# A change to a kernel

A Trainium2 kernel in Tile for eight cores. Each change is traced through the code before it is run; then its result is given, and at the end why.

## The inputs

From the reference program:

~~~python
kernel_name = 'mk_seq_preln_d1_jaxref_r8_6ce528'
_drawn_inputs = setup_float32
def setup_float32(seed: int=0):
    np.random.seed(seed)
    _w = jnp.asarray
    def _L0_attn_setup():
        import jax, jax.numpy as jnp
        import numpy as np
        key = jax.random.key(0)
        ks = jax.random.split(key, 5)
        B, S, D = (1, 512, 256)
        H, Dh = (16, 128)
        scale = 1.0 / np.sqrt(D).astype(np.float32)
        return {'x': jax.random.normal(ks[0], (B, S, D), dtype=jnp.float32), 'W_K': jax.random.normal(ks[1], (H, Dh, D), dtype=jnp.float32) * scale, 'W_Q': jax.random.normal(ks[2], (H, Dh, D), dtype=jnp.float32) * scale, 'W_V': jax.random.normal(ks[3], (H, Dh, D), dtype=jnp.float32) * scale, 'W_O': jax.random.normal(ks[4], (D, H * Dh), dtype=jnp.float32) * scale}
    _L0_attn_in = _L0_attn_setup()
    def _L0_ffn_setup():
        import jax, jax.numpy as jnp
        import numpy as np
        EPS = 1e-08
        def _quantize(w):
            gamma = jnp.mean(jnp.abs(w))
            return jnp.clip(jnp.round(w / (gamma + EPS)), -1.0, 1.0)
        def _bitlinear(x, w):
            return jnp.matmul(x, _quantize(w).T)
        key = jax.random.key(0)
        k1, k2, k3, k4 = jax.random.split(key, 4)
        d, h = (256, 704)
        x = jax.random.normal(k1, (4, 256, d), dtype=jnp.float32)
        w1 = jax.random.normal(k2, (h, d), dtype=jnp.float32)
        w2 = jax.random.normal(k3, (h, d), dtype=jnp.float32)
        w3 = jax.random.normal(k4, (d, h), dtype=jnp.float32)
        return {'x': x, 'w1': w1, 'w2': w2, 'w3': w3}
    _L0_ffn_in = _L0_ffn_setup()
    _d = {'L0_attn_x': _L0_attn_in['x'], 'L0_attn_W_K': _L0_attn_in['W_K'], 'L0_attn_W_Q': _L0_attn_in['W_Q'], 'L0_attn_W_V': _L0_attn_in['W_V'], 'L0_attn_W_O': _L0_attn_in['W_O'], 'L0_ffn_w1': _L0_ffn_in['w1'], 'L0_ffn_w2': _L0_ffn_in['w2'], 'L0_ffn_w3': _L0_ffn_in['w3']}
    _x0 = _d['L0_attn_x']
    _d['L0_attn_x'] = jax.random.normal(jax.random.fold_in(jax.random.key(0), 1), (4, 1024, 256), dtype=_x0.dtype)
    del _x0
    return _d
def setup_float32(seed=0):
    import zlib
    import numpy as np
    out = dict(_drawn_inputs(seed))
    spreads = {}
    factors = {}
    for name, (base, spread) in spreads.items():
        noise = np.random.default_rng([zlib.crc32(name.encode()), seed]).standard_normal(out[name].shape)
        drawn = base * np.exp(spread * noise) if base else spread * noise
        out[name] = jnp.asarray(drawn.astype(out[name].dtype))
    for name, factor in factors.items():
        out[name] = (out[name] * factor).astype(out[name].dtype)
    return out
def setup_inputs():
    return {k: jnp.asarray(v).astype(jnp.bfloat16) for k, v in setup_float32(0).items()}
~~~

## The kernel

This version passes the check below. Parts that the changes do not touch are left out, as marked.

~~~python
from concourse import mybir
import concourse.bass as bass
from concourse.libnrt import (
    PhysicalAddress,
    get_dma_mask_from_physical,
    logical_to_physical_core_id,
)
BF = mybir.dt.bfloat16
F32 = mybir.dt.float32
ACTF = mybir.ActivationFunctionType
OP = mybir.AluOpType
AX = mybir.AxisListType
POOL = mybir.EngineType.Pool
GROUP = [list(range(8))]
# ... lines 15 to 22 left out
def route(arm, rank):
    logical = arm.logical - arm.logical % 8 + rank
# ... lines 25 to 36 left out
class Plan:
# ... lines 38 to 42 left out
    def add(self, name, fn, pe=0.0, after=(), chain=(), psum=None, bufs=1):
        self.tasks.append((name, fn, pe, after, chain, psum, bufs))
    def ready(self, task):
        name, fn, pe, after, chain, psum, bufs = task
        if any(a not in self.done for a in after):
            return None
        at = max([self.done[a] for a in after], default=0.0)
# ... lines 50 to 52 left out
    def emit(self, task):
        name, fn, pe, after, chain, psum, bufs = task
        at = max(self.now, self.ready(task)) if pe else self.ready(task)
# ... lines 56 to 59 left out
        for step in chain:
# ... lines 61 to 63 left out
            first = at if first is None else first
            if len(step) > 1:
                picks.append(e)
        if psum:
            self.held[psum] = self.held[psum][bufs:] + [first + self.HOP] * bufs
        self.done[name] = at + self.HOP
        fn(*picks)
    def run(self):
        while self.tasks:
            best = None
            for task in sorted(self.tasks, key=lambda t: t[2] > 0):
                at = self.ready(task)
                if at is None:
# ... lines 77 to 80 left out
                if best is None or at < best[0] - 1e-9:
# ... lines 82 to 85 left out
def kernel(tc, ins, outs):
# ... lines 87 to 90 left out
    H = 8
# ... lines 92 to 96 left out
    SC = 1.0 / float(128.0) ** 0.5
    with (
        tc.sbuf_pool(name="const", bufs=1) as cp,
        tc.sbuf_pool(name="work", bufs=2) as wp,
        tc.sbuf_pool(name="probs", bufs=30) as pp,
        tc.psum_pool(name="ps_s", bufs=4) as ps_s,
        tc.psum_pool(name="ps_z", bufs=2) as ps_z,
        tc.psum_pool(name="ps_m", bufs=2) as ps_m,
    ):
        xs = cp.tile([128, 8, 256], BF, name="xs")
        xv = x[0].rearrange("(t p) d -> p t d", p=128)
        for i in range(4):
            eng = nc.sync if i % 2 == 0 else nc.scalar
            eng.dma_start(out=xs[:, 2 * i : 2 * i + 2, :], in_=xv[:, 2 * i : 2 * i + 2, :])
        wqT = cp.tile([128, 2, H * 128], BF, name="wqT")
        wkT = cp.tile([128, 2, H * 128], BF, name="wkT")
        wvT = cp.tile([128, 2, H * 128], BF, name="wvT")
        woT = cp.tile([128, H, 256], BF, name="woT")
        w1T = cp.tile([128, 2, HID], BF, name="w1T")
        w2T = cp.tile([128, 2, HID], BF, name="w2T")
        w3T = cp.tile([128, 6, 256], BF, name="w3T")
        for src, dst in ((wq, wqT), (wk, wkT), (wv, wvT)):
            nc.sync.dma_start(out=dst[:], in_=src.rearrange("h p d -> (h p) d"), transpose=True)
        nc.sync.dma_start(out=w1T[:], in_=w1[:, :], transpose=True)
        nc.sync.dma_start(out=w2T[:], in_=w2[:, :], transpose=True)
        nc.sync.dma_start(out=w3T[:, 0:5, :], in_=w3[:, 0:640], transpose=True)
        nc.sync.dma_start(out=w3T[:, 5, :], in_=w3[:, 576:704], transpose=True)
# ... lines 124 to 133 stand in the diff
        nc.gpsimd.affine_select(
            out=ident[:], in_=ident[:], pattern=[[-1, 128]], compare_op=OP.is_equal,
            fill=0.0, base=0, channel_multiplier=1,
        )
        tri = cp.tile([128, 2, 128], BF, name="tri")
        nc.gpsimd.memset(tri[:], 1.0)
        nc.gpsimd.affine_select(
            out=tri[:], in_=tri[:], pattern=[[0, 2], [1, 128]], compare_op=OP.is_ge, fill=0.0, base=0,
            channel_multiplier=-1,
        )
        ones_f = cp.tile([128, 128], F32, name="ones_f")
        nc.vector.memset(ones_f[:], 1.0)
        epsc = cp.tile([128, 1], F32, name="epsc")
        nc.vector.memset(epsc[:], 1e-5)
        mhalf = cp.tile([128, 2], F32, name="mhalf")
        nc.vector.memset(mhalf[:], -0.5)
        warm = cp.tile([128, 512], BF, name="warm")
        nc.vector.memset(warm[:], 0.5)
        qk = cp.tile([128, H, 2, 1024], BF, name="qk")
        V = cp.tile([128, 8, H, 130], BF, name="V")
# ... lines 154 to 162 stand in the diff
                nc.tensor.matmul(p[:], warm[:, 0:128], warm[:], start=True, stop=True)
        late = []
        def stats_of(a):
            st = wp.tile([128, 6], F32, name="st", tag="st", bufs=8)
            nc.vector.bn_stats(st[:], a)
            return st[:]
        def stats(src, dst):
            sts = [wp.tile([128, 6], F32, name="st", tag="st", bufs=8) for _ in src]
            for st, a in zip(sts, src):
                nc.vector.bn_stats(st[:], a)
            for st, b in zip(sts, dst):
                nc.vector.bn_aggr(b, st[:])
        def normalize(dst, src, mv, rs):
            nc.vector.tensor_scalar(
                out=dst, in0=src, scalar1=mv[:, 0:1], scalar2=rs, op0=OP.subtract, op1=OP.mult
            )
        mv1 = cp.tile([128, 8, 2], F32, name="mv1")
        ve1 = cp.tile([128, 8], F32, name="ve1")
        rs1 = cp.tile([128, 8], F32, name="rs1")
        nb1 = cp.tile([128, 8], F32, name="nb1")
        def ln_stats(i):
            ts = range(2 * i, 2 * i + 2)
            stats([xs[:, t, :] for t in ts], [mv1[:, t, :] for t in ts])
        def ln_pow(i):
            sl = slice(2 * i, 2 * i + 2)
            nc.vector.tensor_scalar(out=ve1[:, sl], in0=mv1[:, sl, 1], scalar1=1e-5, scalar2=None, op0=OP.add)
            nc.gpsimd.tensor_tensor(out=rs1[:, sl], in0=ve1[:, sl], in1=mhalf[:], op=OP.pow)
        def ln_sqrt(i):
            sl = slice(2 * i, 2 * i + 2)
            nc.scalar.activation(ve1[:, sl], mv1[:, sl, 1], ACTF.Sqrt, bias=epsc[:])
        def ln_rec(i):
            sl = slice(2 * i, 2 * i + 2)
            nc.vector.reciprocal(rs1[:, sl], ve1[:, sl])
        def ln_apply(i):
            t = 2 * i + 1
            if i >= 2:
                for t in (2 * i, 2 * i + 1):
                    normalize(xh[:, t, :], xs[:, t, :], mv1[:, t, :], rs1[:, t : t + 1])
                return
            nc.vector.scalar_tensor_tensor(
                out=nb1[:, t : t + 1], in0=mv1[:, t, 0:1], scalar=-1.0, in1=rs1[:, t : t + 1], op0=OP.mult,
                op1=OP.mult,
            )
            nc.scalar.activation(
                xh[:, t, :], xs[:, t, :], ACTF.Identity, scale=rs1[:, t : t + 1], bias=nb1[:, t : t + 1]
            )
            t = 2 * i
            normalize(xh[:, t, :], xs[:, t, :], mv1[:, t, :], rs1[:, t : t + 1])
        def ln_transpose(i, eng="dve"):
            pt = ps_m.tile([128, 2, 2, 128], BF, name="pt", tag="m")
            for t in range(2):
                for c in range(2):
                    nc.tensor.transpose(pt[:, c, t, :], xh[:, 2 * i + t, c * 128 : c * 128 + 128], ident[:])
            evac(eng, xT[:, :, 256 * i : 256 * i + 256].rearrange("p c (t q) -> p c t q", t=2), pt[:])
        def evac(eng, o, i):
            if eng == "act":
                nc.scalar.copy(o, i)
            else:
                nc.vector.tensor_copy(o, i)
# ... lines 222 to 231 left out
        def proj_qk(h, w, half, eng):
            ts, hs = slice(512 * half, 512 * half + 512), slice(h * 128, h * 128 + 128)
# ... lines 234 to 236 left out
            else:
                p = ps_s.tile([128, 512], F32, name="p", tag="s")
                for c in range(2):
                    nc.tensor.matmul(p[:], (wqT, wkT)[w][:, c, hs], xT[:, c, ts], start=c == 0, stop=c == 1)
            evac(eng, qk[:, h, w, ts], p[:])
            if (h, w, half) == PAR_AT:
                par_pe.append(nc.tensor.partition_id() % 2)
        PAR_AT = (3, 0, 0)
        def proj_v(t, g, eng):
            p = ps_s.tile([128, 512], F32, name="p", tag="s")
# ... lines 247 to 251 left out
            evac(eng, V[:, t, g * 4 : g * 4 + 4, 0:128], p[:].rearrange("p (h e) -> p h e", h=4))
        rz = cp.tile([128, 4, H, 2, 1], F32, name="rz")
        zTs = [cp.tile([128, H, 256], BF, name=f"zT{c}") for c in range(4)]
        where = {}
        znorm = {}
        def scores(c, h, g, eng=None):
            q0, j0 = c * 256, 2 * g
            w = 384 if g == c else 512
            s = ps_s.tile([128, 512], F32, name="s", tag="s")
            e = pp.tile([128, 512], BF, name="e", tag="e")
            for i in range(2):
                skip = 128 if g == c and i else 0
                nc.tensor.matmul(
                    s[:, 256 * i : 256 * i + 256 - skip],
                    qk[:, h, 1, (j0 + i) * 128 : (j0 + i) * 128 + 128],
                    qk[:, h, 0, q0 + skip : q0 + 256], start=True, stop=True,
                )
                where[c, h, j0 + i] = (e, 256 * i, q0 + skip)
            nc.scalar.activation(e[:, 0:w], s[:, 0:w], ACTF.Exp, scale=SC)
            if g == c:
                d = e[:].rearrange("p (i q) -> p i q", i=2)[:, :, 0:128]
                if eng == "pool":
                    nc.gpsimd.affine_select(
                        out=d, in_=d, pattern=[[0, 2], [1, 128]], compare_op=OP.is_ge, fill=0.0, base=0,
                        channel_multiplier=-1,
                    )
                else:
                    nc.vector.tensor_tensor(out=d, in0=d, in1=tri[:], op=OP.mult)
        def values(c, h):
            q0 = c * 256
            if h % 2 == 0:
                znorm[c, h // 2] = wp.tile([128, 2, 2, 128], BF, name="zn", tag="zn", bufs=3)
            zn = znorm[c, h // 2]
            z = ps_z.tile([128, 2, 130], F32, name="z", tag="z")
            for t in range(2):
                n = 2 * c + t + 1
                for j in range(n):
                    e, off, qs = where[c, h, j]
                    o = off + q0 + t * 128 - qs
                    nc.tensor.matmul(
                        z[:, t, 0:129], e[:, o : o + 128], V[:, j, h, 0:129], start=j == 0, stop=j == n - 1
                    )
            nc.vector.reciprocal(rz[:, c, h, :, :], z[:, :, 128:129])
            nc.vector.tensor_tensor(
# ... lines 296 to 331 stand in the diff
        th = cp.tile([128, 2, 3], F32, name="th")
        junk = cp.tile([128, 6 * 256], BF, name="junk")
        def quant_scale(i, eng):
            v = (wviews[0], wviews[1], wviews[2][:, 0:1280], wviews[2][64:128, 1280:1536])[i]
            p, n = v.shape
            acc = sums[128 - p : 128, i : i + 1]
            if eng == "act":
                nc.scalar.activation(junk[128 - p : 128, 0:n], v, ACTF.Abs, accum_out=acc)
            else:
                nc.vector.reduce_sum(out=acc, in_=v, axis=AX.X, apply_absolute_value=True)
        def quant_join():
            nc.vector.tensor_tensor(out=sums[:, 2:3], in0=sums[:, 2:3], in1=sums[:, 3:4], op=OP.add)
        def quant_total():
            tot = ps_m.tile([128, 3], F32, name="tot", tag="m")
            nc.tensor.matmul(tot[:], ones_f[:], sums[:, 0:3], start=True, stop=True)
            for i, sgn in enumerate((0.5, -0.5)):
                nc.vector.tensor_scalar(
                    out=th[:, i, :], in0=tot[:], scalar1=sgn / (HID * 256.0), scalar2=sgn * 1e-8,
                    op0=OP.mult, op1=OP.add,
                )
        low = [cp.tile([128, 6 * 256], BF, name=f"low{i}") for i in range(3)]
        def quant_low(i):
            v = wviews[i]
            nc.vector.tensor_scalar(
                out=low[i][:, 0 : v.shape[1]], in0=v, scalar1=th[:, 1, i : i + 1], scalar2=None, op0=OP.is_lt
            )
        def quant_high(i):
            v = wviews[i]
            nc.vector.tensor_scalar(out=v, in0=v, scalar1=th[:, 0, i : i + 1], scalar2=None, op0=OP.is_gt)
        def quant_sub(i, k, eng):
            v = wviews[i]
            n = v.shape[1] // 2
            sl = slice(k * n, k * n + n)
            (nc.gpsimd if eng == "pool" else nc.vector).tensor_tensor(
                out=v[:, sl], in0=v[:, sl], in1=low[i][:, sl], op=OP.subtract
# ... lines 367 to 373 stand in the diff
            stats([x1[:]], [mv[:]])
            ve = wp.tile([128, 1], F32, name="ve", tag="ve")
            nc.vector.tensor_scalar(out=ve[:], in0=mv[:, 1:2], scalar1=1e-5, scalar2=None, op0=OP.add)
            nc.gpsimd.tensor_tensor(out=rs[:], in0=ve[:], in1=mhalf[:, 0:1], op=OP.pow)
            ff[c] = [x1, mv, rs]
        def ffn_norm(c):
            x1, mv, rs = ff[c]
            xn = wp.tile([128, 256], BF, name="xn", tag="xn")
            normalize(xn[:], x1[:], mv, rs[:])
            ff[c] = [x1, xn]
        def ffn_flip(c):
            xn = ff[c][1]
            pt = ps_m.tile([128, 2, 128], BF, name="pt2", tag="m")
            for d in range(2):
                nc.tensor.transpose(pt[:, d, :], xn[:, d * 128 : d * 128 + 128], ident[:])
            xnT = wp.tile([128, 2, 128], BF, name="xnT", tag="xnT")
            nc.vector.tensor_copy(xnT[:], pt[:])
            ff[c].append(xnT)
        def ffn_up(c, half):
            ffn_mm(c, half)
# ... lines 394 to 411 stand in the diff
            ups[c, half] = hp[1]
        ups = {}
        def ffn_gate(c, half):
            hid, sg = ff[c][3:5]
# ... lines 416 to 436 stand in the diff
        okall = cp.tile([128, 8, 1], F32, name="okall")
        badi = cp.tile([1, 1], mybir.dt.int32, name="badi")
        def count_fine():
            v = rz[:].rearrange("p c h t o -> p (c h t o)")
            nc.vector.tensor_scalar(out=fine[:], in0=v, scalar1=1e-12, scalar2=None, op0=OP.is_ge)
            nc.vector.scalar_tensor_tensor(
                out=fine[:], in0=v, scalar=1e12, in1=fine[:], op0=OP.is_le, op1=OP.mult
            )
            nc.vector.reduce_sum(out=okc[:], in_=fine[:], axis=AX.X)
        def count_bad():
            tot = ps_m.tile([128, 8], F32, name="okt", tag="m")
            nc.tensor.matmul(tot[:], ones_f[:], okall[:].rearrange("p r o -> p (r o)"), start=True, stop=True)
            got = cp.tile([1, 1], F32, name="got")
            nc.vector.reduce_sum(out=got[:], in_=tot[0:1, :], axis=AX.X)
            nc.vector.tensor_scalar(
                out=badi[:], in0=got[:], scalar1=-1.0, scalar2=8.0 * 128 * 64, op0=OP.mult, op1=OP.add
            )
        def exact(h, t):
            n = 128 * (t + 1)
            sc = wp.tile([128, 1024], F32, name="sc", tag="sc", bufs=1)
            for k in range(0, n, 512):
                m = min(n, k + 512)
                s = ps_s.tile([128, 512], F32, name="s", tag="s")
                nc.tensor.matmul(
                    s[:, 0 : m - k], qk[:, h, 0, t * 128 : t * 128 + 128], qk[:, h, 1, k:m], start=True, stop=True
                )
                nc.vector.tensor_copy(sc[:, k:m], s[:, 0 : m - k])
            nc.gpsimd.affine_select(
                out=sc[:, n - 128 : n], in_=sc[:, n - 128 : n], pattern=[[-1, 128]],
                compare_op=OP.is_ge, fill=-1e10, base=0, channel_multiplier=1,
            )
            top = wp.tile([128, 1], F32, name="top", tag="top")
            nc.vector.reduce_max(out=top[:], in_=sc[:, 0:n], axis=AX.X)
            nc.vector.tensor_scalar(out=top[:], in0=top[:], scalar1=-SC, scalar2=None, op0=OP.mult)
            e = wp.tile([128, 1024], BF, name="ex", tag="ex", bufs=1)
            nc.scalar.activation(e[:, 0:n], sc[:, 0:n], ACTF.Exp, scale=SC, bias=top[:])
            eT = wp.tile([128, 1024], BF, name="eT", tag="eT", bufs=1)
            z = ps_z.tile([128, 2, 130], F32, name="z", tag="z")
            for j in range(t + 1):
                pt = ps_m.tile([128, 128], BF, name="pe", tag="m")
                nc.tensor.transpose(pt[:], e[:, j * 128 : j * 128 + 128], ident[:])
                nc.vector.tensor_copy(eT[:, j * 128 : j * 128 + 128], pt[:])
            for j in range(t + 1):
                nc.tensor.matmul(
                    z[:, 0, 0:129], eT[:, j * 128 : j * 128 + 128], V[:, j, h, 0:129], start=j == 0, stop=j == t
                )
            nc.vector.reciprocal(top[:], z[:, 0, 128:129])
            zn = wp.tile([128, 128], BF, name="zx", tag="zx")
            nc.vector.tensor_scalar(out=zn[:], in0=z[:, 0, 0:128], scalar1=top[:], scalar2=None, op0=OP.mult)
            pt = ps_m.tile([128, 128], BF, name="pe", tag="m")
            nc.tensor.transpose(pt[:], zn[:], ident[:])
            nc.vector.tensor_copy(zTs[t // 2][:, h, t % 2 * 128 : t % 2 * 128 + 128], pt[:])
        ov = out.rearrange("b (c h p) d -> b c p h d", h=2, p=128)
# ... lines 490 to 497 stand in the diff
        def send_gather(c, arm):
            me = arm.logical % 8
# ... lines 500 to 507 stand in the diff
                need = [0] * len(sets)
                for r in range(1, 8):
# ... lines 510 to 529 stand in the diff
            ln_sqrt(0)
            for t in (2, 3):
                bn = stats_of(xs[:, t, :])
                late.append((mv1[:, t, :], bn))
            ln_rec(0)
            ln_apply(0)
            for dst, bn in late:
                nc.vector.bn_aggr(dst, bn)
            ln_sqrt(1)
            ln_rec(1)
            ln_apply(1)
            nc.scalar.activation(epsc[:], mhalf[:, 0:1], ACTF.Exp)
            ln_transpose(0)
            heat(3)
            ln_transpose(1)
            for h in range(3):
                proj_early(h)
            ln_stats(2)
            ln_pow(2)
            ln_stats(3)
            ln_pow(3)
# ... lines 551 to 556 stand in the diff
        def p_qk(h, half):
            for w in range(2):
                plan.add(
                    f"qk{w}{h}{half}", F(proj_qk, h, w, half), 0.263 if (h, w, half) in early else 0.526, [f"x{half}", f"w{w}"], [OUT], "s"
                )
        def p_v(t, g):
            plan.add(f"v{t}{g}", F(proj_v, t, g), 0.526, [f"x{t // 4}", "w2"], [OUT], "s")
        def p_attn(c, h):
            for g in range(c, -1, -1):
                n = 384 if g == c else 512
                chain = [dict(act=0.051 + 0.833e-3 * n)]
                if g == c:
                    chain.append(dict(pool=0.4, dve=0.25))
                plan.add(
                    f"s{c}{h}{g}", F(scores, c, h, g), n / 1950,
                    [f"qk0{h}{c // 2}", f"qk1{h}{c // 2}"] + [f"qk1{h}0"], chain, "s",
# ... lines 573 to 591 stand in the diff
            plan.add(f"e{c}", F(talk, c, gc), 0, [f"t{c}"] + ([f"d{gc}"] if gc is not None else []), [dict(pool=1.0)])
            plan.add(f"m{c}", F(out_mine, c), 1.05, flips + ["wo"], [dict(dve=0.335)], "m")
        def p_norm(c):
            plan.add(
                f"r{c}", F(ffn_stats, c), 0, [f"e{c}", f"m{c}"],
                [dict(dve=0.335), dict(dve=0.335), dict(dve=0.08), dict(dve=0.08), dict(pool=0.6)],
            )
            plan.add(f"n{c}", F(ffn_norm, c), 0, [f"r{c}"], [dict(dve=0.33)])
            plan.add(f"b{c}", F(ffn_flip, c), 0.132, [f"n{c}"], [dict(dve=0.25)], "m")
        def p_ffn(c):
            for half in range(2):
                plan.add(
# ... lines 604 to 613 stand in the diff
                plan.add(f"a{i}", F(quant_scale, i), 0, ["ffw", f"z1{3 + i}"], [us])
            plan.add("az", lambda: nc.vector.memset(w3T[0:64, 5, :], 0.0), 0, ["a3"], [dict(dve=0.1)])
            plan.add("aj", quant_join, 0, [f"a{i}" for i in range(4)], [dict(dve=0.07)])
            plan.add("th", F(quant_total), 0.1, ["aj"], [dict(dve=0.4)], "m")
        def p_quant(i):
            plan.add(f"l{i}", F(quant_low, i), 0, ["th", f"z2{2 * i}"], [dict(dve=0.56)])
            plan.add(f"h{i}", F(quant_high, i), 0, [f"l{i}", f"z2{2 * i + 1}"], [dict(dve=0.56)])
            for k in range(2):
                plan.add(f"s{i}{k}", F(quant_sub, i, k), 0, [f"h{i}"], [dict(pool=1.6, dve=0.5)])
# ... lines 623 to 631 stand in the diff
                plan.free.update(dve=3.3, act=0.0, pool=6.0)
                for t in range(4):
                    p_v(t, 0)
                p_qk(2, 0)
                p_qk(3, 0)
                for i in (2, 3):
                    plan.add(f"lt{i}", F(ln_transpose, i), 0.264, ["x2"], [dict(dve=0.331, act=0.478)], "m")
                plan.add("x1", lambda: None, 0, ["lt2", "lt3"])
                for h in range(4):
                    p_attn(0, h)
                    p_attn(1, h)
                for t in range(4):
# ... lines 644 to 646 left out
                for h in range(4, 8):
                    p_attn(0, h)
                    p_attn(1, h)
# ... lines 650 to 654 left out
                p_attn(2, 0)
                p_attn(2, 1)
                p_out(0)
                p_quant(0)
                p_attn(2, 2)
                p_attn(2, 3)
                p_out(1)
                p_quant(1)
                for t in range(4, 8):
                    p_v(t, 1)
                for h in range(4, 8):
                    p_qk(h, 1)
                p_norm(0)
                p_quant(2)
                p_attn(2, 4)
                p_attn(2, 5)
                p_norm(1)
                p_ffn(0)
# ... lines 673 to 727 stand in the diff
                    ffn_up(c, 0)
                    ffn_up(c, 1)
                    ffn_down(c)
                    talk(None, c)
~~~

## The check

Each version is built for the chip and then run in the instruction-level simulator with its race detector on. The run must end, and the outputs must be finite and agree with the reference within bounds. A version can fail by a data race, a semaphore race, a deadlock, NaN or inf, wrong values, a read of memory that it has not written, or a refusal by the build. The simulator fills memory that was never written with NaN and refuses most reads of bytes that still belong to an earlier tile. Tile gives a tile its slot at its first write; tiles of one tag take their slots in the order in which the code first writes them, while other ready work may be reordered; a deadlock over slots is found when the kernel is built.

## Change 1, to the kernel above

~~~diff
--- before.py
+++ after.py
@@ -124,10 +124,10 @@
         nc.sync.dma_start(out=woT[:], in_=wo[:, :], transpose=True)
         par_s = nc.sync.partition_id() % 2
         par_pe = []
-        xo = cp.tile([128, 4, 256], BF, name="xo")
+        xo = cp.tile([128, 3, 256], BF, name="xo")
         xmv = x[0].rearrange("(c h p) d -> h p c d", h=2, p=128)
         nc.sync.dma_start(
-            out=xo[:], in_=xmv[bass.ds(1 - par_s, 1), :, :, :].rearrange("o p c d -> (o p) c d")
+            out=xo[:], in_=xmv[bass.ds(1 - par_s, 1), :, 0:3, :].rearrange("o p c d -> (o p) c d")
         )
         ident = cp.tile([128, 128], BF, name="ident")
         nc.gpsimd.memset(ident[:], 1.0)
@@ -154,9 +154,15 @@
         nc.gpsimd.memset(V[:, :, :, 128:130], 1.0)
         xT = cp.tile([128, 2, 1024], BF, name="xT")
         xh = cp.tile([128, 8, 256], BF, name="xh")
-        gat = cp.tile([128, 4, 8, 256], BF, name="gat")
-        recv = cp.tile([128, 4, 256], F32, name="recv")
-        send = cp.tile([128, 4, 256], F32, name="send")
+        gat = cp.tile([128, 3, 8, 256], BF, name="gat")
+        gat2 = cp.tile([128, 2, 5, 256], BF, name="gat2")
+        recv = cp.tile([128, 5, 256], F32, name="recv")
+        send = cp.tile([128, 5, 256], F32, name="send")
+        nc.gpsimd.memset(recv[:, 3:5, :], 0.0)
+        hid_t = [cp.tile([128, 6, 128], BF, name=f"hid{c}") for c in (3, 4)]
+        for h in hid_t:
+            nc.gpsimd.memset(h[:], 0.0)
+        par_v = nc.vector.partition_id() % 2
         def heat(n):
             p = ps_z.tile([128, 512], F32, name="heat", tag="z")
             for _ in range(n):
@@ -296,36 +302,81 @@
                 out=zn[:, h % 2, :, :], in0=z[:, :, 0:128], in1=rz[:, c, h, :, :].to_broadcast([128, 2, 128]),
                 op=OP.mult,
             )
-        def flip(c, hp, eng, heads=(0, 1)):
+        def flip(c, hp, eng):
             zn = znorm[c, hp]
-            n = len(heads)
+            pt = ps_m.tile([128, 2, 2, 128], BF, name="pt", tag="m")
+            for i in range(2):
+                for t in range(2):
+                    nc.tensor.transpose(pt[:, i, t, :], zn[:, i, t, :], ident[:])
+            evac(eng, zTs[c][:, 2 * hp : 2 * hp + 2, :], pt[:].rearrange("p a t q -> p a (t q)"))
+        def scores_t(c, h, g, eng=None):
+            T = c + 3
+            keys = range(4 * g, min(4 * g + 4, T + 1))
+            w = 128 * len(keys)
+            s = ps_s.tile([128, 512], F32, name="s", tag="s")
+            e = pp.tile([128, 512], BF, name="e", tag="e")
+            for i, j in enumerate(keys):
+                nc.tensor.matmul(
+                    s[:, 128 * i : 128 * i + 128], qk[:, h, 1, j * 128 : j * 128 + 128],
+                    qk[:, h, 0, T * 128 : T * 128 + 128], start=True, stop=True,
+                )
+                where[c, h, j] = e[:, 128 * i : 128 * i + 128]
+            nc.scalar.activation(e[:, 0:w], s[:, 0:w], ACTF.Exp, scale=SC)
+            if g:
+                d = e[:, w - 128 : w]
+                if eng == "pool":
+                    nc.gpsimd.affine_select(
+                        out=d, in_=d, pattern=[[1, 128]], compare_op=OP.is_ge, fill=0.0, base=0,
+                        channel_multiplier=-1,
+                    )
+                else:
+                    nc.vector.tensor_tensor(out=d, in0=d, in1=tri[:, 0, :], op=OP.mult)
+        def values_t(c, heads):
+            T, h0, n = c + 3, heads[0], len(heads)
+            zn = znorm[c, h0] = wp.tile([128, 2, 128], BF, name="znt", tag="znt", bufs=5)
+            z = ps_z.tile([128, 2, 130], F32, name="z", tag="z")
+            for i, h in enumerate(heads):
+                for j in range(T + 1):
+                    nc.tensor.matmul(z[:, i, 0:129], where[c, h, j], V[:, j, h, 0:129], start=j == 0, stop=j == T)
+            r = rz[:, 3, h0 : h0 + n, c - 3, :]
+            nc.vector.reciprocal(r, z[:, 0:n, 128:129])
+            nc.vector.tensor_tensor(
+                out=zn[:, 0:n, :], in0=z[:, 0:n, 0:128], in1=r.to_broadcast([128, n, 128]), op=OP.mult
+            )
+        def flip_t(c, heads, eng):
+            zn, h0, n = znorm[c, heads[0]], heads[0], len(heads)
             pool, tag = (ps_s, "s") if n == 1 else (ps_m, "m")
-            pt = pool.tile([128, n, 2, 128], BF, name="pt", tag=tag)
-            for i, hh in enumerate(heads):
-                for t in range(2):
-                    nc.tensor.transpose(pt[:, i, t, :], zn[:, hh, t, :], ident[:])
-            h = 2 * hp + heads[0]
-            evac(eng, zTs[c][:, h : h + n, :], pt[:].rearrange("p a t q -> p a (t q)"))
+            pt = pool.tile([128, n, 128], BF, name="pt", tag=tag)
+            for i in range(n):
+                nc.tensor.transpose(pt[:, i, :], zn[:, i, :], ident[:])
+            q = (c - 3) * 128
+            evac(eng, zTs[3][:, h0 : h0 + n, q : q + 128], pt[:])
         rows = {}
         def out_rows(c, w, heads=range(H)):
-            off = (par_pe[0] if w else 1 - par_pe[0]) * 128
+            if c < 3:
+                zT, off = zTs[c], (par_pe[0] if w else 1 - par_pe[0]) * 128
+            else:
+                zT, off = zTs[3], (c - 3) * 128
             if heads[0] == 0:
                 rows[c, w] = ps_m.tile([128, 256], F32, name="po", tag="m")
             for h in heads:
                 nc.tensor.matmul(
-                    rows[c, w][:], zTs[c][:, h, bass.ds(off, 128)], woT[:, h, :], start=h == 0, stop=h == H - 1
+                    rows[c, w][:], zT[:, h, bass.ds(off, 128)], woT[:, h, :], start=h == 0, stop=h == H - 1
                 )
         def out_theirs(c, first=0):
             out_rows(c, 0, range(first, H))
-            nc.vector.tensor_tensor(out=send[:, c, :], in0=rows[c, 0][:], in1=xo[:, c, :], op=OP.add)
+            res = xo[:, c, :] if c < 3 else xs[:, c + 3, :]
+            nc.vector.tensor_tensor(out=send[:, c, :], in0=rows[c, 0][:], in1=res, op=OP.add)
+            if c == 4:
+                mine[c] = rows[c, 0]
+            if c == 3:
+                mine[c] = cp.tile([128, 256], F32, name=f"mine{c}")
+                nc.vector.tensor_copy(mine[c][:], rows[c, 0][:])
         mine = {}
         def out_mine(c, first=0):
             out_rows(c, 1, range(first, H))
-            if c < 3:
-                mine[c] = cp.tile([128, 256], F32, name=f"mine{c}")
-                nc.vector.tensor_copy(mine[c][:], rows[c, 1][:])
-            else:
-                mine[c] = rows[c, 1]
+            mine[c] = cp.tile([128, 256], F32, name=f"mine{c}")
+            nc.vector.tensor_copy(mine[c][:], rows[c, 1][:])
         sums = cp.tile([128, 4], F32, name="sums")
         nc.vector.memset(sums[:], 0.0)
         wviews = [w[:].rearrange("p c n -> p (c n)") for w in (w1T, w2T, w3T)]
@@ -367,7 +418,7 @@
             )
         ff = {}
         def ffn_stats(c):
-            x1 = wp.tile([128, 256], F32, name="x1", tag="x1")
+            x1 = wp.tile([128, 256], F32, name="x1", tag="x1", bufs=4)
             nc.vector.tensor_tensor(out=x1[:], in0=mine[c][:], in1=recv[:, c, :], op=OP.add)
             mv = wp.tile([128, 2], F32, name="mv", tag="mv")
             rs = wp.tile([128, 1], F32, name="rs", tag="rs")
@@ -394,18 +445,21 @@
             ffn_gate(c, half)
         def ffn_mm(c, half):
             xnT = ff[c][2]
+            W = 128 if c < 3 else 64
+            off = 0 if c < 3 else par_pe[0] * 64
             if half == 0:
-                ff[c].append(wp.tile([128, 6, 128], BF, name="hid", tag="hid"))
-                ff[c].append(wp.tile([128, 6, 128], BF, name="sg", tag="sg"))
+                ff[c].append(wp.tile([128, 6, W], BF, name="hid", tag="hid", bufs=3) if c < 3 else hid_t[c - 3])
+                ff[c].append(wp.tile([128, 6, W], BF, name="sg", tag=f"sg{W}"))
             sg = ff[c][4]
             n = 2 if half else 4
-            hp = [ps_s.tile([128, 4, 128], F32, name=f"hp{i}", tag="s") for i in range(2)]
+            hp = [ps_s.tile([128, 4, W], F32, name=f"hp{i}", tag="s") for i in range(2)]
             for dst, wT in zip(hp, (w1T, w2T)):
                 for k in range(n):
                     o = KO[4 * half + k]
                     for d in range(2):
                         nc.tensor.matmul(
-                            dst[:, k, :], wT[:, d, o : o + 128], xnT[:, d, :], start=d == 0, stop=d == 1
+                            dst[:, k, :], wT[:, d, o : o + 128], xnT[:, d, bass.ds(off, W)],
+                            start=d == 0, stop=d == 1,
                         )
             hs = slice(4 * half, 4 * half + n)
             nc.scalar.activation(sg[:, hs, :], hp[0][:, 0:n, :], ACTF.Tanh, scale=0.5)
@@ -416,21 +470,22 @@
             n = 2 if half else 4
             hs = slice(4 * half, 4 * half + n)
             nc.vector.scalar_tensor_tensor(
-                out=hid[:, hs, :], in0=sg[:, hs, :], scalar=1.0, in1=ups[c, half][:, 0:n, :], op0=OP.add, op1=OP.mult
+                out=hid[:, hs, :] if c < 3 else hid[:, hs, bass.ds(par_v * 64, 64)], in0=sg[:, hs, :], scalar=1.0, in1=ups[c, half][:, 0:n, :], op0=OP.add, op1=OP.mult
             )
         def ffn_down(c):
             ffn_sum(c)
             ffn_out(c)
-        def ffn_sum(c):
+        def ffn_sum(c, ks=range(6)):
             x1, hid = ff[c][0], ff[c][3]
-            y = ps_m.tile([128, 256], F32, name="y", tag="m")
-            for k in range(6):
+            if ks[0] == 0:
+                ff[c].append(ps_m.tile([128, 256], F32, name="y", tag="m"))
+            y = ff[c][-1]
+            for k in ks:
                 nc.tensor.matmul(y[:], hid[:, k, :], w3T[:, k, :], start=k == 0, stop=k == 5)
-            ff[c].append(y)
         def ffn_out(c):
             x1, y = ff[c][0], ff[c][-1]
             nc.vector.scalar_tensor_tensor(
-                out=gat[:, c, 0, :], in0=y[:], scalar=0.5, in1=x1[:], op0=OP.mult, op1=OP.add
+                out=gat[:, c, 0, :] if c < 3 else gat2[:, c - 3, 0, :], in0=y[:], scalar=0.5, in1=x1[:], op0=OP.mult, op1=OP.add
             )
         fine = cp.tile([128, 4 * H * 2], F32, name="fine")
         okc = cp.tile([128, 1], F32, name="okc")
@@ -490,8 +545,10 @@
         line = []
         def send_exchange(c, arm):
             pid, rid, mask = route(arm, (arm.logical % 8) ^ 1)
+            to = (arm.logical + 1) % 2 * 64
+            sl = slice(0, 128) if c < 3 else slice(to, to + 64)
             line[0].remote_dma(
-                recv[:, c, :], send[:, c, :], remote_sem=line[1][c],
+                recv[sl, c, :], send[sl, c, :], remote_sem=line[1][c],
                 pid=pid, routing_id=rid, dma_engine_mask=bits(mask),
             )
             line[0].wait_inc(line[1][c], popcount(bits(mask)), acquire=[recv[:, c, :]])
@@ -500,8 +557,13 @@
             sets = line[2][c]
             if me:
                 pid, rid, mask = route(arm, 0)
+                if c < 3:
+                    dst, src = gat[:, c, me, :], gat[:, c, 0, :]
+                else:
+                    sl = slice(me % 2 * 64, me % 2 * 64 + 64)
+                    dst, src = gat2[sl, c - 3, 1 + me // 2, :], gat2[sl, c - 3, 0, :]
                 line[0].remote_dma(
-                    gat[:, c, me, :], gat[:, c, 0, :], remote_sem=sets[me * len(sets) // 8],
+                    dst, src, remote_sem=sets[me * len(sets) // 8],
                     pid=pid, routing_id=rid, dma_engine_mask=bits(mask),
                 )
             else:
@@ -510,20 +572,33 @@
                     logical = arm.logical - arm.logical % 8
                     src = logical_to_physical_core_id(logical + r, arm.node_id_4, trn_type="TRN2")
                     need[r * len(sets) // 8] += popcount(bits(get_dma_mask_from_physical(src, arm.pa.phys)))
-                w = 8 // len(sets)
                 for k, n in enumerate(need):
-                    line[0].wait_inc(sets[k], n, acquire=[gat[:, c, w * k : w * k + w, :]])
+                    if c < 3:
+                        got = gat[:, c, :, :]
+                    elif len(sets) == 1:
+                        got = gat2[:, c - 3, 1:5, :]
+                    else:
+                        got = gat2[:, c - 3, 1 + 2 * k : 3 + 2 * k, :]
+                    line[0].wait_inc(sets[k], n, acquire=[got])
         def talk(xc, gc):
             for arm in tc.SwitchCoreId([POOL]):
                 if xc is not None:
                     send_exchange(xc, arm)
                 if gc is not None:
                     send_gather(gc, arm)
-            if gc is not None:
+            if gc is not None and gc < 3:
                 for b in range(4):
-                    (nc.scalar if b % 2 and gc == 3 else nc.sync).dma_start(
-                        out=ov[b, gc], in_=gat[:, gc, 2 * b : 2 * b + 2, :]
-                    )
+                    nc.sync.dma_start(out=ov[b, gc], in_=gat[:, gc, 2 * b : 2 * b + 2, :])
+            elif gc is not None:
+                o = out.rearrange("b (t p) d -> t p b d", p=128)[gc + 3]
+                g = gat2[:, gc - 3, :, :]
+                nc.sync.dma_start(out=o[0:64, 0, :], in_=g[0:64, 0, :])
+                nc.sync.dma_start(out=o[64:128, 0, :], in_=g[64:128, 1, :])
+                if gc == 3:
+                    nc.sync.dma_start(out=o[:, 1:4, :], in_=g[:, 2:5, :])
+                else:
+                    nc.sync.dma_start(out=o[:, 1, :], in_=g[:, 2, :])
+                    nc.scalar.dma_start(out=o[:, 2:4, :], in_=g[:, 3:5, :])
         with tc.manual_schedule(engines={PE, DVE, ACT, POOL}):
             heat(9)
             ln_stats(0)
@@ -551,6 +626,7 @@
             ln_apply(2)
             ln_apply(3)
             nc.gpsimd.memset(gat[:, :, 1:8, :].bitcast(F32), 0.0)
+            nc.gpsimd.memset(gat2[:, :, 1:5, :].bitcast(F32), 0.0)
         plan = Plan(dict(s=4, z=2, m=2))
         F = lambda f, *a: (lambda *picks: f(*a, *picks))
         OUT = dict(dve=0.593, act=0.478)
@@ -573,19 +649,41 @@
                 )
             plan.add(
                 f"z{c}{h}", F(values, c, h), 0.066 * (4 * c + 3),
-                (["u20"] if (c, h) == (3, 7) else []) + [f"s{c}{h}{g}" for g in range(c + 1)] + [f"v{t}{h // 4}" for t in range(2 * c + 2)],
+                [f"s{c}{h}{g}" for g in range(c + 1)] + [f"v{t}{h // 4}" for t in range(2 * c + 2)],
                 [dict(dve=0.2), dict(dve=0.335)], "z",
             )
-            if (c, h // 2) == (3, 3):
-                plan.add(
-                    f"f33{'ab'[h % 2]}", lambda eng: flip(c, 3, eng, (h % 2,)), 0.132,
-                    [f"z{c}{h}", "o0" if h % 2 else "z37"], [dict(dve=0.2, act=0.27)], "s",
-                )
-            elif h % 2:
+            if h % 2:
                 plan.add(
                     f"f{c}{h // 2}", F(flip, c, h // 2), 0.264, [f"z{c}{h - 1}", f"z{c}{h}"],
                     [dict(dve=0.331, act=0.478)], "m",
                 )
+        def p_attn_t(c, heads):
+            T, n = c + 3, len(heads)
+            for h in heads:
+                for g in (1, 0):
+                    w = 128 * (T - 3) if g else 512
+                    chain = [dict(act=0.051 + 0.833e-3 * w)]
+                    if g:
+                        chain.append(dict(pool=0.4, dve=0.15))
+                    plan.add(
+                        f"s{c}{h}{g}", F(scores_t, c, h, g), w / 1950, [f"qk0{h}1", f"qk1{h}0", f"qk1{h}1"], chain, "s"
+                    )
+            last = (c, heads[-1]) == (4, 7)
+            plan.add(
+                f"z{c}{heads[0]}", F(values_t, c, heads), 0.066 * (T + 1) * n,
+                (["u20"] if last else [])
+                + [f"s{c}{h}{g}" for h in heads for g in range(2)] + [f"v{t}{heads[0] // 4}" for t in range(T + 1)],
+                [dict(dve=0.2), dict(dve=0.335 if n == 2 else 0.2)], "z",
+            )
+            after = [f"z{c}{heads[0]}"] + (["o0"] if last else ["z47"] if n == 1 else [])
+            plan.add(
+                f"f{c}{heads[0]}", lambda eng: flip_t(c, heads, eng), 0.066 * n, after,
+                [dict(dve=0.2, act=0.27) if n == 2 else dict(dve=0.14, act=0.17)], "s" if n == 1 else "m",
+            )
+        def p_out_t(gc):
+            plan.add("t3", F(out_theirs, 3), 1.05, [f"f3{h}" for h in (0, 2, 4, 6)], [dict(dve=0.67)], "m")
+            plan.add("e3", F(talk, 3, gc), 0, ["t3", f"d{gc}"], [dict(pool=1.0)])
+            plan.add("m3", lambda: None, 0, ["t3"])
         def p_out(c, gc=None):
             flips = [f"f{c}{k}" for k in range(4)]
             plan.add(f"t{c}", F(out_theirs, c), 1.05, flips + ["wo"], [dict(dve=0.335)], "m")
@@ -604,10 +702,7 @@
                     f"u{c}{half}", F(ffn_up, c, half), 0.54 if half else 1.06, [f"b{c}", "q0", "q1"],
                     [dict(act=0.27 if half else 0.48), dict(dve=0.33 if half else 0.6)], "s", 2,
                 )
-            plan.add(
-                f"d{c}", F(ffn_down, c), 0.79, [f"u{c}0", f"u{c}1", "q2"],
-                [dict(dve=0.335)], "m",
-            )
+            plan.add(f"d{c}", F(ffn_down, c), 0.79, [f"u{c}0", f"u{c}1", "q2"], [dict(dve=0.335)], "m")
         def p_scale():
             for i in range(4):
                 us = dict(act=1.35, dve=1.55) if i < 3 else dict(act=0.36, dve=0.335)
@@ -623,9 +718,9 @@
             plan.add(f"q{i}", lambda: None, 0, [f"s{i}{k}" for k in range(2)])
         with tc.manual_schedule(engines={PE, DVE, ACT}):
             with tc.collective(
-                replica_groups=GROUP, shared_outs=[recv[:], gat[:], okall[:]], sems=10
+                replica_groups=GROUP, shared_outs=[recv[:], gat[:], gat2[:], okall[:]], sems=12
             ) as cc:
-                line[:] = cc, cc.sems[0:4], [[g] for g in cc.sems[4:7]] + [cc.sems[7:9]]
+                line[:] = cc, cc.sems[0:5], [[g] for g in cc.sems[5:9]] + [cc.sems[9:11]]
                 plan.done.update(x0=0.0, x2=3.3, w0=0.0, w1=1.4, w2=3.4, ffw=14.0, wo=20.0)
                 p_qk(0, 0)
                 p_qk(1, 0)
@@ -673,55 +768,67 @@
                 p_attn(2, 6)
                 p_attn(2, 7)
                 p_ffn(1)
-                p_attn(3, 0)
-                p_attn(3, 1)
+                p_attn_t(3, (0, 1))
+                p_attn_t(3, (2, 3))
                 p_out(2, 0)
-                for h in range(2, 5):
-                    p_attn(3, h)
-                plan.add("g1", F(talk, None, 1), 0, ["e2"], [dict(pool=3.0)])
+                p_attn_t(3, (4, 5))
+                p_attn_t(3, (6, 7))
                 p_norm(2)
-                for h in range(5, 8):
-                    p_attn(3, h)
+                p_attn_t(4, (0, 1))
+                p_out_t(1)
+                p_attn_t(4, (2, 3))
+                p_attn_t(4, (4, 5))
+                p_norm(3)
+                p_attn_t(4, (6,))
+                p_attn_t(4, (7,))
                 plan.add(
-                    "o0", F(out_rows, 3, 0, range(6)), 0.79, ["f30", "f31", "f32", "b2", "d1", "z37", "f33a"], [dict(none=0)], "m"
+                    "o0", F(out_rows, 4, 0, range(6)), 0.79, ["f40", "f42", "f44", "b3", "z47", "f46"],
+                    [dict(none=0)], "m",
                 )
                 plan.add(
-                    "u20", F(ffn_up, 2, 0), 1.06, ["b2", "z35"], [dict(act=0.48), dict(dve=0.6)], "s", 2
+                    "u20", F(ffn_up, 2, 0), 1.06, ["b2", "z44"], [dict(act=0.48), dict(dve=0.6)], "s", 2
                 )
                 plan.run()
-                out_theirs(3, 6)
-                talk(3, None)
-                out_mine(3)
+                out_theirs(4, 6)
+                talk(4, None)
                 ffn_mm(2, 1)
-                heat(4)
-                ffn_stats(3)
+                ffn_mm(3, 0)
+                ffn_mm(3, 1)
                 ffn_gate(2, 1)
-                ffn_norm(3)
                 ffn_sum(2)
-                ffn_flip(3)
+                ffn_stats(4)
+                ffn_gate(3, 0)
+                ffn_gate(3, 1)
                 ffn_out(2)
                 talk(None, 2)
+                ffn_norm(4)
+                ffn_sum(3, range(4))
+                ffn_flip(4)
+                ffn_sum(3, range(4, 6))
+                ffn_out(3)
+                talk(None, 3)
                 count_fine()
-                ffn_up(3, 0)
-                ffn_up(3, 1)
-                ffn_down(3)
+                ffn_up(4, 0)
+                ffn_up(4, 1)
+                ffn_down(4)
                 cc.remote_dma_broadcast_einops(
-                    okall[:], okc[:], remote_sem=cc.sems[9], repeat="R p f -> S p R f"
-                )
-                cc.wait_inc(cc.sems[9], 16, acquire=[okall[:]])
+                    okall[:], okc[:], remote_sem=cc.sems[11], repeat="R p f -> S p R f"
+                )
+                cc.wait_inc(cc.sems[11], 16, acquire=[okall[:]])
                 count_bad()
-                talk(None, 3)
+                talk(None, 4)
         bad = nc.values_load(badi[0:1, 0:1], min_val=0, max_val=8 * 128 * 64)
         with tc.If(bad > 0):
             for t in range(8):
                 for h in range(H):
                     exact(h, t)
-            with tc.collective(replica_groups=GROUP, shared_outs=[recv[:], gat[:]], sems=9) as cc:
-                line[:] = cc, cc.sems[0:4], [[g] for g in cc.sems[4:7]] + [cc.sems[7:9]]
-                for c in range(4):
+            with tc.collective(replica_groups=GROUP, shared_outs=[recv[:], gat[:], gat2[:]], sems=11) as cc:
+                line[:] = cc, cc.sems[0:5], [[g] for g in cc.sems[5:9]] + [cc.sems[9:11]]
+                for c in range(5):
                     out_theirs(c)
                     talk(c, None)
-                    out_mine(c)
+                    if c < 3:
+                        out_mine(c)
                     ffn_stats(c)
                     ffn_norm(c)
                     ffn_flip(c)
~~~

### Trace

1. The diff, hunk by hunk.
   - `xo`: four slabs become three, with its DMA.
   - Buffers: `gat` goes to 3 slabs; `gat2` [128,2,5,256] and two `hid_t` are new; `recv`/`send` have 5 slabs; memsets of `recv[:, 3:5, :]` and `hid_t`; `par_v` on VectorE.
   - `scores_t`, `values_t`, `flip_t`: one 128-row query tile, T = c+3, for c = 3, 4; tag `znt` bufs 5; `out_rows`/`out_theirs` branch on c; new `mine3`.
   - `x1` bufs 4; `hid` bufs 3; `sg128`/`sg64`; width W = 64 for c ≥ 3; `ffn_sum` in parts.
   - `send_exchange`, `send_gather`, `talk`: half-partition transfers and new output DMAs.
   - `gat2` memset; plan tasks `p_attn_t`, `p_out_t`; new dependencies; 12 semaphores; new tail; fallback over 5 slabs.

2. Attention indices. For c=3, T=6: g=0 has keys 0..3 (w=512), g=1 has keys 4..6 (w=384), matching `128 * (T - 3)`. For c=4, g=1 has keys 4..7, w=512. The last block is masked by `d = e[:, w - 128 : w]` with q−p ≥ 0, which is the diagonal block. `values_t` walks j=0..T, every `where[c, h, j]` being set by the two score tasks it waits on. `rz[:, 3, h0:h0+n, c-3, :]` has shape [128,n,1], as does `z[:, 0:n, 128:129]`; c=3 and 4 fill both t positions, so all 64 values per partition are written for `count_fine`. Closed.

3. Is the residual counted once for c ≥ 3? Each core forms all 128 rows of its partial. `send` is partial plus `xs[:, c + 3, :]` (tiles 6 and 7) and `mine` is the bare partial. Then `x1 = mine + recv` has the residual once, in the half that arrives. Even core: `to` = 64, so it writes the odd peer's partitions 64..127; the odd core's `to` = 0. Each receives its own parity half. The other half of `recv` is zero by the memset, so it is finite. Closed.

4. Feed-forward halves. `off = par_pe[0] * 64` selects 64 token columns; the hidden output goes to `bass.ds(par_v * 64, 64)`; the remaining columns of `hid_t` were zeroed. PE uses a PE register and VectorE its own. The PSUM tile [128,4,64] F32 is 1 KiB, one bank. `ffn_down` reads 128 columns, all written. Closed by `nc.gpsimd.memset(h[:], 0.0)`.

5. Gather. Rank 1 writes slot 1, partitions 64..127; ranks 2 and 3 write slot 2; 4 and 5 slot 3; 6 and 7 slot 4. The output reads `g[0:64, 0, :]`, `g[64:128, 1, :]` and slots 2..4. With two semaphores, r=1..3 map to k=0 and r=4..7 to k=1; the acquires are slots 1:3 and 3:5. These agree. Nonzero ranks read slots 1..4 from the memset. Semaphores: 0..4 exchange, 5..8 single gathers, 9..10 the split one, 11 the count, 12 in all; the fallback uses 0..10 of 11. Closed.

6. Can the plan deadlock? `z47` waits for `u20`, which waits for `b2` and `z44`; neither needs `z47`. `o0` waits for `z47`, `f46` and `b3`; `f46` needs `z46` and `z47`; `f47` follows `o0`. `b3` leads through `r3`, `e3` to `t3` and `d1`. No cycle. The old direct `d1` dependency of `o0` is replaced through `e3`, so no later `m` task of the plan meets the held `rows[4, 0]`.

7. Tail slots. Tag `s` has four: `ffn_mm(2,1)` takes two, `ffn_mm(3,0)` two, `ffn_mm(3,1)` wants two more. Does PE wait for ever? It waits for the Tanh and `ffn_gate(2, 1)`. On VectorE that gate follows only the send addition, which PE has already fed. It closes. Tag `m`: `rows[4, 0]` and y2 hold both slots; `ffn_sum(3, range(4))` takes the slot freed by `ffn_stats(4)`; the `ffn_flip(4)` tile takes y2's after `ffn_out(2)`. Both precede it in code. `xnT` for c=4 replaces c=2's, whose last read, `ffn_mm(2, 1)`, is earlier. x1 of c=4 replaces c=0's, finished at `d0`.

8. SBUF space grows, in bytes per partition: `gat2` +5120, `gat` −4096, `xo` −512, `recv`/`send` +2048, `hid_t` +3072, `hid` +1536, `sg` +1536, `x1` +2048, `znt` +2560, `mine3` +1024. Net +14336. That is large enough to add the whole.

9. Pool `const`: `xs` 4096; `wqT`, `wkT`, `wvT` 12288; `woT` 4096; `w1T`, `w2T` 5632 (HID = 704 from the input shapes); `w3T` 3072; `xo` 1536; `ident`, `tri`, `ones_f` 1280; `warm` 1024; running 33024. `qk` 32768 and `V` 16640: 82432. `xT`, `xh` 8192: 90624. `gat` 12288, `gat2` 5120: 108032. `recv`, `send` 10240: 118272. `hid_t` 3072, `rz` 256: 121600. `zTs` 16384: 137984. `mine0..3` 4096: 142080. `junk` 3072, `low` 9216, `fine` 256: 154624. Small tiles, about 256 unpadded.

10. Pool `work`: `zn` 3072, `znt` 2560, `st` 192, `x1` 4096, `xn` 1024, `xnT` 1024, `hid` 4608, `sg128` 3072, `sg64` 1536, `sc` 4096, `ex` 2048, `eT` 2048, `zx` 512, plus about 40 of small tiles: about 29928. Pool `probs`: 30 × 1024 = 30720.

11. Total: 154880 + 29928 + 30720 = 215528 bytes, before padding. The Trainium skill's SBUF page gives 224 KiB active less a 16 KiB descriptor scratch, about 208 KiB = 212992. The excess is 2536 bytes. Before the change the same sum is 215528 − 14336 = 201192, which fits, so the passing version does not contradict the limit.

12. Can anything shrink it? The pools are open together in one `with`, each tag keeps its own `bufs` slots, and the `const` names are distinct. `sc`, `ex` and `eT` belong to tags of the same `work` pool although used only under `If`. Left-out lines can only add tiles. The one doubt is whether the builder holds the 16 KiB back: against 229376 bytes the total would fit.

13. Weighing. The data path, semaphores and slots close; the riskiest new access, the half-partition `recv`, is closed by its memset and parity slices. The fault that would be met first, on every schedule, is the space sum, about 2.5 KiB over the usable SBUF. The forecast is a refusal by the build for lack of SBUF, with the reservation of step 12.

Verdict before the run: the build refuses it (chance of passing: 42 in 100).

### Result

The version was refused by the build.

~~~text
ValueError: Not enough space for pool "probs" with 30 kb per partition, max_allocated=0 in MemoryType.SB. There was 26.9375 kb per partition left
Pool allocated at kernel.py:127
~~~

## Trying a fix

Steps 8 to 12 found this fault: the SBUF pools outgrow the partition. In the message, pool "probs" needs 30 kb and 26.9375 kb is left, so 3136 bytes are missing; step 11 estimated 2536 before padding. The fallback tiles `ex` and `eT` reserve 4096 bytes that the idle `low` tiles can supply.

~~~diff
--- before.py
+++ after.py
@@ -524,7 +524,7 @@
             nc.vector.reduce_max(out=top[:], in_=sc[:, 0:n], axis=AX.X)
             nc.vector.tensor_scalar(out=top[:], in0=top[:], scalar1=-SC, scalar2=None, op0=OP.mult)
-            e = wp.tile([128, 1024], BF, name="ex", tag="ex", bufs=1)
+            e = low[0]
             nc.scalar.activation(e[:, 0:n], sc[:, 0:n], ACTF.Exp, scale=SC, bias=top[:])
-            eT = wp.tile([128, 1024], BF, name="eT", tag="eT", bufs=1)
+            eT = low[1]
             z = ps_z.tile([128, 2, 130], F32, name="z", tag="z")
             for j in range(t + 1):
~~~

Dropping two single-slot tags of 2048 bytes returns 4096 against 3136 missing, leaving 960. `low` is read last by `quant_sub`, long before the `If`, and is 1536 elements wide against 1024 needed. Reuse from one `exact` call to the next carries the same dependencies as one slot did. The remaining risks are the thin margin and a fault of the new schedule that the refusal hid, such as slots of `znt`, `e` or PSUM; the traced tail order appears sound. Chance of passing: 72 in 100.

The patched version passed the check.

The run confirms that the two dropped tags free enough SBUF and that the refusal hid no second fault that the check meets; the patched version was not run on a chip. No printed line shows whether the run entered `tc.If(bad > 0)`, so the pass alone does not prove the values that `exact` computes in the borrowed tiles; that part rests on the reading of the code above. The patch cures the fault for the check and gives up nothing of the change: the fallback borrows `low[0]` and `low[1]` after `quant_sub` has read them. Writing the `Abs` results of `junk` into `low[2]` would free 3072 bytes, 64 too few alone.

## Why change 1 failed

All SBUF pools are open in one `with`, so their slots must fit together, the fallback's included. The build enforces this, as its message shows, and the Trainium skill's SBUF page gives the roughly 208 KiB usable. Before the change the pools were 14336 bytes smaller, which left about 11200 bytes to spare. The untouched pool "probs" is only the one that no longer fits.

On a chip. The build refuses this version, so no program exists and nothing reaches a chip.

The trace in hindsight. The forecast was right. Steps 8 to 11 decided it; the growth of 14336 and the listed tiles recount correctly. Step 11's "The excess is 2536 bytes" is too low: the message gives 3136, and step 13's "about 2.5 KiB" repeats it. The missing 600 bytes are probably mostly padding, which step 11 left out by its own words. Step 12's open doubt, whether the 16 KiB is held back, is settled: 184808 counted for "const" and "work" plus 27584 left is 212392, close to 212992 and far from 229376. The closings of steps 2 to 7 agree with the patched version, which keeps those lines and passed.

To carry over. When a change adds tiles, tags or `bufs` to a kernel near full SBUF, add up every pool in bytes against about 208 KiB, counting tiles used only in a fallback branch and leaving room for padding.
